# A change to a kernel

A Trainium2 kernel in raw Bass. Each change is traced through the code before it is run; then its result is given, and at the end why.

## The inputs

The reference program's inputs, by name, type and shape:

~~~text
x: float32 [128, 128, 2048]
itok_B_0_15: int32 [128]
itok_B_8_3872: int32 [128]
L0_cond_weights: float32 [16, 128, 128]
L1_cond_log_dt: float32 [128]
L1_cond_C: float32 [128, 64, 2]
L1_cond_log_A_real: float32 [128, 64]
L1_cond_A_imag: float32 [128, 64]
L1_cond_D: float32 [128]
~~~

## The kernel

This version passes the check below. Parts that the changes do not touch are left out, as marked.

~~~python
import concourse.bass as bass
from concourse import mybir
from contextlib import ExitStack
B, H, T = 128, 128, 2048
P = 128
N = 64
NCOND = 16
CHUNK = 256
NSEG = 2
SEG = T // NSEG
NCH = SEG // CHUNK
NBLK = SEG // P
BANK = 512
NQ = SEG // BANK
SLOTS = 4
GROUPS = H // SLOTS
AHEAD = 4
ROWS_FIRST = B + AHEAD
SETUP = 2, 4, 19, 20, 28, 29
ROW_GROUPS = (B - AHEAD) // SLOTS
PAD = 1024
PIECE = 256
COPIES = 16
KROW = P + CHUNK
ROUND = 12582912.0
LOG2E = 1.4426950408889634
LN2 = (0.693359375, -2.12194440e-4)
TWO_PI = (6.28125, 1.9350051879882812e-3, 3.019915981956752e-7)
INV_2PI = 0.15915494309189535
SIN_SCALE = 6.283185
EXP_POLY = [1 / 5040, 1 / 720, 1 / 120, 1 / 24, 1 / 6, 0.5, 1.0, 1.0]
HIGH, LOW = 17, 16
NEXP = HIGH + LOW
NTRIG = 2 * NEXP
COL_P1, COL_P2, COL_Q1, COL_Q2 = 0, HIGH, 2 * HIGH, 2 * HIGH + LOW
COL_M, COL_R, COL_DP = NTRIG, NTRIG + 2, NTRIG + 4
NCOL = NTRIG + 5
HS = 16
C_EYE, C_SWAP, C_ONES, C_TAU, C_OFF, C_EXP, C_DELTA = 0, 128, 256, 384, 384 + NTRIG, 384 + 2 * NTRIG, 384 + 2 * NTRIG + NEXP
NCONST = C_DELTA + CHUNK
def s4d_program(nc, x, cond, length, weights, log_dt, c_in, log_a_real, a_imag, d_in, const_in, out):
    fp32, fp32r, int32, uint8 = mybir.dt.float32, mybir.dt.float32r, mybir.dt.int32, mybir.dt.uint8
    ALU = mybir.AluOpType
    ACT = mybir.ActivationFunctionType
    x1_dram = [nc.dram_tensor(f"x1_scratch{i}", (B, H * SEG + PAD), fp32, kind="Internal").ap() for i in range(NSEG)]
    k_dram = nc.dram_tensor("k_scratch", (H, COPIES, 3 * KROW), fp32, kind="Internal").ap()
    b_dram = nc.dram_tensor("b_scratch", (H, P, 4 * P), fp32, kind="Internal").ap()
    edge_dram = nc.dram_tensor("edge_scratch", (H, P, B), fp32, kind="Internal").ap()
    ctx = ExitStack()
    with ctx:
        def sb(name, shape, dt=fp32):
            return ctx.enter_context(nc.sbuf_tensor(name, shape, dt))
        def sem(name):
            return ctx.enter_context(nc.semaphore(name))
        views = ExitStack()
        tile_r = [views.enter_context(nc.sbuf_tensor(f"tile_r{i}", [P, SEG], fp32r)) for i in range(SLOTS)]
# ... lines 57 to 60 left out
        row_x = [sb(f"row_x{i}", [P, SEG]) for i in range(SLOTS)]
# ... lines 62 to 65 left out
        w_all = sb("w_all", [P, NCOND, P])
        w_sel = [sb(f"w_sel{i}", [P, P]) for i in range(SLOTS)]
# ... lines 68 to 71 left out
        eye_r = sb("eye_r", [P, P], fp32r)
        cond_sb = sb("cond_sb", [1, NSEG * B], int32)
        len_i = sb("len_i", [P, 1], int32)
        len_f = sb("len_f", [P, 1])
        step_i = decay_cols[:, 0:T].bitcast(int32)
        mask = sb("mask", [P, T], uint8)
        table = sb("table", [P, H, NCOL])
        par = [sb(f"par{i}", [P, NCOL]) for i in range(SLOTS)]
        outer = sb("outer", [P, 2, CHUNK])
        e_mat = [sb(f"e_mat{i}", [P, CHUNK]) for i in range(SLOTS)]
        e_hi = [sb(f"e_hi{i}", [P, CHUNK], fp32r) for i in range(SLOTS)]
        e_lo = [sb(f"e_lo{i}", [P, CHUNK], fp32r) for i in range(SLOTS)]
        halves = sb("halves", [P, N])
        m_mat = [sb(f"m_mat{i}", [P, P]) for i in range(2)]
        r_mat = [sb(f"r_mat{i}", [P, P]) for i in range(SLOTS)]
        ck_all = sb("ck_all", [P, H, 2], fp32r)
        ck = [sb(f"ck{i}", [P, 2], fp32r) for i in range(2)]
        b_mat = [sb(f"b_mat{i}", [P, 2, 2, P], fp32r) for i in range(SLOTS)]
        b_hi, b_lo = [b[:, 0, :, :] for b in b_mat], [b[:, 1, :, :] for b in b_mat]
        k_rows = [sb(f"k_rows{i}", [COPIES, 3, KROW]) for i in range(2)]
        toep = [sb(f"toep{i}", [P, P]) for i in range(SLOTS)]
        t_hi = [sb(f"t_hi{i}", [P, CHUNK], fp32r) for i in range(SLOTS)]
        t_lo = [sb(f"t_lo{i}", [P, CHUNK], fp32r) for i in range(SLOTS)]
        state = [sb(f"state{i}", [P, P]) for i in range(NCH)]
        edge = [sb(f"edge{i}", [P, P]) for i in range(2)]
        s_hi = [sb(f"s_hi{i}", [P, P], fp32r) for i in range(NCH)]
        s_lo = [sb(f"s_lo{i}", [P, P], fp32r) for i in range(NCH)]
        set_up = ctx.enter_context(ExitStack())
        def early(name, shape):
            return set_up.enter_context(nc.sbuf_tensor(name, shape, fp32))
# ... lines 102 to 106 left out
        trig_arg = early("trig_arg", [P, 2, N])
        trig_out = early("trig_out", [P, 2, N])
        turned = early("turned", [P, 5, P])
        ar_t = early("ar_t", [P, H])
        f_t = early("f_t", [P, H])
        d_bc = early("d_bc", [P, H])
        ex_all = early("ex", [P, 5, HS * NEXP])
        ex, ex_i = [ex_all[:, i, :] for i in range(4)], ex_all[:, 4, :].bitcast(int32)
        tg = [early(f"tg{i}", [P, HS, NTRIG]) for i in range(2)]
        set_up.close()
        x_hi = [sb(f"x_hi{i}", [P, SEG], fp32r) for i in range(2)]
        x_lo = [sb(f"x_lo{i}", [P, SEG], fp32r) for i in range(2)]
        w_hi = [sb(f"w_hi{i}", [P, P], fp32r) for i in range(2)]
        w_lo = [sb(f"w_lo{i}", [P, P], fp32r) for i in range(2)]
        bank = [ctx.enter_context(nc.psum_tensor(f"bank{i}", [P, BANK], fp32)) for i in range(8)]
        y_bank, t_bank, s_bank, gen_bank, row_bank = bank[0:2], bank[2:4], bank[4:6], bank[6], bank[7]
        b_part = gen_bank[:, 0:CHUNK].rearrange("p (a n) -> p a n", a=2)
        k_part = gen_bank[:, CHUNK:2 * CHUNK]
        consts_in = sem("consts_in")
        pads_zeroed = sem("pads_zeroed")
        x_loaded = [sem(f"x_loaded{i}") for i in range(SLOTS)]
        w_in = sem("w_in")
        w_ready = sem("w_ready")
        eye_made = sem("eye_made")
        w_picked = sem("w_picked")
        x1_stored = [sem(f"x1_stored{i}") for i in range(SLOTS)]
        row_halved = sem("row_halved")
        row_split = sem("row_split")
        row_made = sem("row_made")
        row_taken = sem("row_taken")
        dve_step = sem("dve_step")
        pool_step = sem("pool_step")
        steps_made = sem("steps_made")
        base_arg = sem("base_arg")
        base_trig = sem("base_trig")
        base_done = sem("base_done")
        turned_done = sem("turned_done")
        turned_kept = sem("turned_kept")
        sin_arg = sem("sin_arg")
# ... lines 146 to 149 left out
        par_ready = sem("par_ready")
        e_ready = sem("e_ready")
        mats_ready = sem("mats_ready")
        gen_made = sem("gen_made")
        b_half = sem("b_half")
        b_stored = [sem(f"b_stored{i}") for i in range(SLOTS)]
# ... lines 156 to 158 left out
        e_split = sem("e_split")
        k_made = sem("k_made")
# ... lines 161 to 175 left out
        y_made = sem("y_made")
# ... lines 177 to 193 left out
        def row_groups(eng, group, *setup):
            group(0)
            for first, last, share in zip((1,) + SETUP, SETUP + (GROUPS,), setup + (None,)):
                with eng.Fori(first, last) as g:
                    group(g)
                if share:
                    share()
            for g in range(GROUPS, ROWS_FIRST // SLOTS):
                group(g)
        def channel_groups(eng, group):
            group(0, 0, True)
            with eng.Fori(1, ROW_GROUPS - 1) as g:
                group(g, 0, True)
            group(ROW_GROUPS - 1, 0, True)
            for g in range(ROW_GROUPS, GROUPS):
                group(g, 0, False)
            with eng.Fori(GROUPS, NSEG * GROUPS - 1) as g:
                group(g, 1, False)
            group(NSEG * GROUPS - 1, 1, False)
        def later(g, j, seg, d):
            k, gd = g * SLOTS + (j + d), g + (j + d) // SLOTS
            if isinstance(g, int):
                if k >= NSEG * H:
                    return None
                seg = k // H
            return seg, k, gd
        def states_before(seg, k):
            return k * NCH if seg == 0 else k * (NCH - 1) + H
        def splits_before(seg, k):
            return k * (NCH - 1) if seg == 0 else k * NCH - H
        def mats_before(seg, k):
            return k * 2 if seg == 0 else k + H
        def e_before(seg, k):
            return k * 3
        block = ctx.enter_context(nc.Block())
        NSETUP = 7
        @block.sync
        def _(sp):
            sp.dma_start(const[:, :], const_in).then_inc(w_in, 16)
            sp.dma_start(w_all[:, :, :], weights.rearrange("k c d -> c k d")).then_inc(w_in, 16)
            for dst, src in ((cond_sb[:, 0:B], cond.rearrange("(a b) -> a b", a=1)),
                             (cond_sb[:, B:2 * B], cond.rearrange("(a b) -> a b", a=1)),
# ... lines 236 to 238 left out
                sp.dma_start(dst, src).then_inc(consts_in, 16)
            sp.dma_start(d_bc[:, :], d_in.rearrange("(a h) -> a h", a=1).to_broadcast([P, H])).then_inc(consts_in, 16)
            def load_row(n, j, seg, b):
                if not (isinstance(n, int) and n < SLOTS):
                    sp.wait_ge(row_made, n * NQ - (SLOTS - 1) * NQ)
                sp.dma_start(row_x[j][:, :], x[bass.ds(b, 1), :, seg * SEG:(seg + 1) * SEG].rearrange("a c t -> (a c) t")).then_inc(x_loaded[j], 16)
            def rows(g, seg):
                for j in range(SLOTS):
                    n = g * SLOTS + j
                    load_row(n, j, seg, n if seg == 0 else n - B)
            def load_x1(seg, k, j, gd):
                if isinstance(k, int) and k % H == 0:
                    for i in range(SLOTS):
                        sp.wait_ge(x1_stored[i], 16 * (B // SLOTS) * (seg + 1))
                if not (isinstance(k, int) and k < SLOTS):
                    sp.wait_ge(x2_stored[j], gd * 16)
                sp.dma_start(tile[j], x1_dram[seg][:, bass.ds(k * SEG - seg * H * SEG, SEG)]).then_inc(x1_loaded[j], 16)
            def store_kernel(k, j):
                i = j % 2
                sp.wait_ge(k_ready, k + 1)
                sp.dma_start(k_dram[bass.ds(k, 1), :, :].rearrange("a s w -> (a s) w"), k_rows[i][:, :, :].rearrange("s n w -> s (n w)")).then_inc(k_stored[i], 16)
            def load_toeplitz(seg, k, j, gd):
                if seg == 0:
                    sp.wait_ge(k_stored[j % 2], gd * 32 + (j // 2 + 1) * 16)
                else:
                    sp.wait_ge(y_made, k * NQ - 3 * NQ)
                row = k_dram[bass.ds(k - seg * H, 1), 0:1, 0:1]
                for n, dst, first in ((1, t_hi[j][:, :].bitcast(fp32), 0), (2, t_lo[j][:, :].bitcast(fp32), 0), (0, toep[j][:, :], P)):
                    skewed = bass.AP(row.tensor, row.offset + (n * KROW + first), [[3 * KROW + P // COPIES, COPIES], [1, P // COPIES], [1, CHUNK - first]])
                    sp.dma_start(dst, skewed).then_inc(toep_loaded[j], 16)
            def store_x2(seg, k, j):
                sp.wait_ge(y_taken, k * NQ + NQ)
                sp.dma_start(out[:, bass.ds(k - seg * H, 1), seg * SEG:(seg + 1) * SEG].rearrange("b a t -> b (a t)"), tile[j]).then_inc(x2_stored[j], 16)
            def load_edge(k, j):
                i = j % 2
                if isinstance(k, int) and k < H + 2:
                    sp.wait_ge(edge_saved[i], 16 * (H // 2))
                else:
                    sp.wait_ge(s_split, k * NCH - (2 * NCH + H - 1))
                    sp.wait_ge(s_made, k * (NCH - 1) + (H + 1 - 2 * (NCH - 1)))
                sp.dma_start(edge[i][:, :], edge_dram[bass.ds(k - H, 1), :, :].rearrange("a n b -> (a n) b")).then_inc(edge_loaded[i], 16)
            def store_b(k, j):
                sp.wait_ge(b_ready, k + 1)
                sp.dma_start(b_dram[bass.ds(k, 1), :, :].rearrange("a s n -> (a s) n"), b_mat[j][:, :, :, :].bitcast(fp32).rearrange("s h a n -> s (h a n)")).then_inc(b_stored[j], 16)
            def load_b(k, j):
                if isinstance(k, int) and k < H + SLOTS:
                    sp.wait_ge(b_stored[j], 16 * GROUPS)
                sp.wait_ge(y_made, k * NQ - 3 * NQ)
                sp.dma_start(b_mat[j][:, :, :, :].bitcast(fp32).rearrange("s h a n -> s (h a n)"), b_dram[bass.ds(k - H, 1), :, :].rearrange("a s n -> (a s) n")).then_inc(b_loaded[j], 16)
            rows(0, 0)
            with sp.Fori(1, SETUP[-1] + 1) as g:
# ... lines 290 to 306 left out
            for n in range(ROWS_FIRST, ROWS_FIRST + 3):
                load_row(n, n % SLOTS, 1, n - B)
            def channels(g, seg, with_rows):
                for j in range(SLOTS):
                    k = g * SLOTS + j
                    after, then, third = (later(g, j, seg, d) for d in (1, 2, 3))
                    j1, j2, j3 = ((j + d) % SLOTS for d in (1, 2, 3))
                    if with_rows and not (isinstance(g, int) and k + 3 >= B - AHEAD):
                        load_row(k + ROWS_FIRST + 3, j3, 1, k + AHEAD + 3)
                    if then and then[0] == 0 and not (isinstance(k, int) and k == 0):
                        store_b(k + 2, j2)
                    if then:
                        load_toeplitz(then[0], k + 2, j2, then[2])
                    if then and then[0] == 1 and not (isinstance(k, int) and k < H):
                        load_edge(k + 2, j2)
                    if third and third[0] == 1:
                        load_b(k + 3, j3)
                    if third:
                        load_x1(third[0], k + 3, j3, third[2])
                    if seg == 0:
                        sp.wait_ge(s_ready, states_before(0, k) + NCH)
                        sp.dma_start(edge_dram[bass.ds(k, 1), :, :].rearrange("a n b -> (a n) b"), edge[j % 2][:, :]).then_inc(edge_saved[j % 2], 16)
                    if then and then[0] == 1 and isinstance(k, int) and k < H:
                        load_edge(k + 2, j2)
                    if third and third[0] == 0:
                        store_kernel(k + 3, j3)
                    store_x2(seg, k, j)
# ... lines 334 to 337 left out
        def _(pool):
            done = [0]
            def link(ins):
                done[0] += 1
                ins.then_inc(pool_step, 1)
                pool.wait_ge(pool_step, done[0])
            for i in range(2):
# ... lines 345 to 349 left out
            def bc(ap, k):
                return ap.unsqueeze(2).to_broadcast([P, HS, k])
            for q in range(H // HS):
                hs = slice(q * HS, (q + 1) * HS)
                w, r = tg[0][:, :, :], tg[1][:, :, :]
                link(pool.tensor_tensor(w, bc(f_t[:, hs], NTRIG), tau.unsqueeze(1).to_broadcast([P, HS, NTRIG]), ALU.mult))
                for last in (False, True):
                    link(pool.tensor_scalar(r, w, ROUND, -ROUND, ALU.add, ALU.add))
                    if last:
                        link(pool.tensor_tensor(table[:, hs, 0:NTRIG], w, r, ALU.subtract))
                    else:
                        link(pool.tensor_tensor(w, w, r, ALU.subtract))
                        link(pool.tensor_tensor(w, w, off.unsqueeze(1).to_broadcast([P, HS, NTRIG]), ALU.add))
                pool.sem_inc(sin_arg, 1)
            pool.wait_ge(sin_done, 2)
            pool.wait_ge(decay_done, 1)
            for q in range(H // HS):
                hs = slice(q * HS, (q + 1) * HS)
                for col, k0, k in ((COL_P1, 0, HIGH), (COL_P2, 0, HIGH), (COL_Q1, HIGH, LOW), (COL_Q2, HIGH, LOW)):
                    link(pool.tensor_tensor(table[:, hs, col:col + k], table[:, hs, col:col + k], decay[:, hs, k0:k0 + k], ALU.mult))
            link(pool.tensor_copy(table[:, :, COL_R], table[:, :, COL_P1 + HIGH - 1]))
            link(pool.tensor_scalar(table[:, :, COL_R + 1], table[:, :, COL_P2 + HIGH - 1], -1.0, None, ALU.mult))
            link(pool.tensor_scalar(table[:, :, COL_DP], d_bc[:, :], 1.0, None, ALU.add))
            pool.wait_ge(ck_split, 1)
            def make_e(seg, k, j):
                if not (isinstance(k, int) and k < SLOTS):
                    pool.wait_ge(y_made, k * NQ - 3 * NQ)
                    pool.wait_ge(e_ready, e_before(seg, k))
                if seg == 0:
                    pool.tensor_copy(ck[j % 2][:, :], ck_all[:, bass.ds(k, 1), :].rearrange("p a n -> p (a n)"))
                pool.tensor_copy(par[j][:, :], table[:, bass.ds(k - seg * H, 1), :].rearrange("p a k -> p (a k)")).then_inc(par_ready, 1)
                pool.wait_ge(par_ready, k + 1)
                for n, (p0, q0) in enumerate(((COL_P1, COL_Q1), (COL_P2, COL_Q2))):
                    pool.tensor_tensor(outer[:, n, :].rearrange("p (a b) -> p a b", b=LOW),
                                       par[j][:, p0:p0 + LOW].unsqueeze(2).to_broadcast([P, LOW, LOW]),
                                       par[j][:, q0:q0 + LOW].unsqueeze(1).to_broadcast([P, LOW, LOW]),
                                       ALU.mult).then_inc(e_ready, 1)
                pool.wait_ge(e_ready, e_before(seg, k) + 2)
                pool.tensor_tensor(e_mat[j][:, :], outer[:, 0, CHUNK - 1::-1], outer[:, 1, CHUNK - 1::-1], ALU.add).then_inc(e_ready, 1)
            for k in range(SLOTS):
                if k:
                    pool.wait_ge(e_ready, e_before(0, k))
                if k == 2:
                    pool.wait_ge(gen_made, 1)
                if k == 3:
                    pool.wait_ge(gen_made, 2)
                make_e(0, k, k)
            def split_row(m, j):
                i = j % 2
                pool.wait_ge(row_halved, m + 1)
                pool.tensor_tensor(w_lo[i][:, :], w_sel[j][:, :], w_hi[i][:, :].bitcast(fp32), ALU.subtract)
                for at in range(0, SEG, PIECE):
                    cols = slice(at, at + PIECE)
                    last = pool.tensor_tensor(x_lo[i][:, cols], row_x[j][:, cols], x_hi[i][:, cols].bitcast(fp32), ALU.subtract)
                last.then_inc(row_split, 1)
            for m in range(2):
                split_row(m, m)
            def channels(g, with_rows):
                for j in range(SLOTS):
                    make_e(0, g * SLOTS + j, j)
                    if with_rows or j < 2:
                        split_row(g * SLOTS + (j - 2), (j + 2) % SLOTS)
            with pool.Fori(1, ROW_GROUPS) as g:
                channels(g, True)
            for g in range(ROW_GROUPS, GROUPS):
                channels(g, False)
            with pool.Fori(GROUPS, NSEG * GROUPS) as g:
                for j in range(SLOTS):
                    make_e(1, g * SLOTS + j, j)
        @block.scalar
        def _(act):
            def base_sines():
                act.wait_ge(base_arg, 1)
                nc.scalar.activation(trig_out[:, :, :], trig_arg[:, :, :], ACT.Sin, scale=SIN_SCALE).then_inc(base_trig, 1)
            def pick_w(n, j):
                if isinstance(n, int) and n == 0:
                    act.wait_ge(w_ready, 1)
                if not (isinstance(n, int) and n < SLOTS):
                    act.wait_ge(row_made, n * NQ - (SLOTS - 1) * NQ)
                which = act.value_load(cond_sb[0:1, bass.ds(n, 1)], min_val=0, max_val=NCOND - 1)
                nc.scalar.activation(w_sel[j][:, :], w_all[:, bass.ds(which, 1), :].rearrange("c k d -> c (k d)"), ACT.Copy).then_inc(w_picked, 1)
            def halve_x(m, j, q):
                i, n, cols = j % 2, m + ROWS_FIRST, slice(q * BANK, (q + 1) * BANK)
                if q == 0:
                    act.wait_ge(row_made, n * NQ - NQ)
                    act.wait_ge(x_loaded[j], n * 4 + (16 - j * 4))
                nc.scalar.activation(x_hi[i][:, cols], row_x[j][:, cols], ACT.Copy)
            def condition_of(m):
                return act.value_load(cond_sb[0:1, bass.ds(m + ROWS_FIRST, 1)], min_val=0, max_val=NCOND - 1)
            def halve_w(m, j, which):
                w = w_all[:, bass.ds(which, 1), :].rearrange("c k d -> c (k d)")
                nc.scalar.activation(w_sel[j][:, :], w, ACT.Copy)
                nc.scalar.activation(w_hi[j % 2][:, :], w, ACT.Copy).then_inc(row_halved, 1)
            def take_row(n, j, q, from_bank):
                if q == 0 and not (isinstance(n, int) and n < SLOTS):
                    act.wait_ge(x1_stored[j], n * 4 - j * 4)
                act.wait_ge(row_made, n * NQ + (q + 1))
                nc.scalar.activation(row_y[j][:, q * BANK:(q + 1) * BANK], from_bank[:, :], ACT.Copy).then_inc(row_taken, 1)
            def store_row(n, j, seg, b):
                act.wait_ge(row_taken, n * NQ + NQ)
                act.dma_start(x1_dram[seg][bass.ds(b, 1), 0:H * SEG].rearrange("a (h t) -> (a h) t", t=SEG), row_y[j][:, :]).then_inc(x1_stored[j], 16)
            def rows(g):
                for j in range(SLOTS):
                    n = g * SLOTS + j
                    for q in range(NQ):
                        take_row(n, j, q, bank[(j % 2) * NQ + q])
                        if q == 0:
                            pick_w(n + 2, (j + 2) % SLOTS)
                    if isinstance(g, int) and g >= GROUPS:
                        store_row(n, j, 1, n - B)
                    else:
                        store_row(n, j, 0, n)
            def keep_parameters():
                act.wait_ge(turned_done, 5)
                for n, dst in enumerate((ar_t[:, :], f_t[:, :], table[:, :, COL_M], table[:, :, COL_M + 1])):
                    last = nc.scalar.activation(dst, bank[4][:, n * P:(n + 1) * P], ACT.Copy)
                last.then_inc(turned_kept, 1)
                nc.scalar.activation(ck_all[:, :, 0], bank[5][:, 0:P], ACT.Copy).then_inc(turned_kept, 1)
            def make_sines(half):
                act.wait_ge(sin_arg, H // HS)
                part = table[:, half * (H // 2):(half + 1) * (H // 2), 0:NTRIG]
                nc.scalar.activation(part, part, ACT.Sin, scale=SIN_SCALE).then_inc(sin_done, 1)
            def keep_b(k, j):
                act.wait_ge(gen_made, k + 1)
                act.wait_ge(k_made, k + 1)
                if not (isinstance(k, int) and k < SLOTS):
                    act.wait_ge(b_stored[j], k * 4 - j * 4)
                nc.scalar.activation(b_hi[j], b_part, ACT.Copy).then_inc(b_half, 1)
            def halve_e(seg, k, j):
                act.wait_ge(e_ready, e_before(seg, k) + 3)
                nc.scalar.activation(e_hi[j][:, :], e_mat[j][:, :], ACT.Copy).then_inc(e_half, 1)
            def first_matrices(k):
                for e in ((0, 1), (2,))[k]:
                    halve_e(0, e, e)
                keep_b(k, k)
            act.wait_ge(consts_in, 16 * (NSETUP + 1))
            act.wait_ge(w_in, 32)
            nc.scalar.activation(eye_r[:, :], eye, ACT.Copy).then_inc(eye_made, 1)
            pick_w(0, 0)
            pick_w(1, 1)
            row_groups(act, rows, base_sines, keep_parameters, lambda: make_sines(0), lambda: make_sines(1), lambda: first_matrices(0), lambda: first_matrices(1))
            def keep_u(k, j, q):
                act.wait_ge(u_made, k * NQ + (q + 1))
                blocks = t_bank[q][:, :].rearrange("s (k b) -> s k b", b=B)
                nc.scalar.activation(u_odd[j % 2][:, 2 * q:2 * q + 2, :], blocks[:, 1::2, :], ACT.Copy)
                nc.scalar.activation(u_hi[j % 2][:, 4 * q:4 * q + 4, :], blocks, ACT.Copy).then_inc(u_half, 1)
            def keep_s(seg, k, j, c):
                made = states_before(seg, k) + c
                act.wait_ge(s_made, made)
                if c == NCH and not (isinstance(k, int) and k < 2):
                    act.wait_ge(edge_saved[j % 2], k * 8 - j % 2 * 8)
                dst = edge[j % 2] if c == NCH else state[c]
                nc.scalar.activation(dst[:, :], s_bank[j % 2][:, (c - 1) * P:c * P], ACT.Copy).then_inc(s_ready, 1)
                if c < NCH:
                    act.wait_ge(s_ready, made)
                    nc.scalar.activation(s_hi[c][:, :], state[c][:, :], ACT.Copy).then_inc(s_half, 1)
            def halve_edge(k, j, gd):
                act.wait_ge(edge_loaded[j % 2], gd * 32 + (j // 2 + 1) * 16 - 16 * H // 2)
                act.wait_ge(y_made, k * NQ)
                nc.scalar.activation(s_hi[0][:, :], edge[j % 2][:, :], ACT.Copy).then_inc(s_half, 1)
            keep_b(2, 2)
            for q in range(NQ):
                keep_u(0, 0, q)
            for q in range(NQ):
                halve_x(0, 0, q)
            halve_w(0, 0, condition_of(0))
            def channels(g, seg, with_rows):
                for j in range(SLOTS):
                    k = g * SLOTS + j
                    j1, j3 = (j + 1) % SLOTS, (j + 3) % SLOTS
                    after, third = later(g, j, seg, 1), later(g, j, seg, 3)
                    next_row = with_rows and not (isinstance(g, int) and k + 1 >= B - AHEAD)
                    if next_row:
                        for q in range(NQ):
                            halve_x(k + 1, j1, q)
                        which = condition_of(k + 1)
                    if seg == 1:
                        halve_edge(k, j, g)
                    keep_s(seg, k, j, 1)
                    if next_row:
                        halve_w(k + 1, j1, which)
                    keep_s(seg, k, j, 2)
                    if third:
                        halve_e(third[0], k + 3, j3)
                    for q in range(NQ):
                        if after:
                            keep_u(k + 1, j1, q)
                    keep_s(seg, k, j, 3)
                    if with_rows:
                        take_row(k + ROWS_FIRST, j, 0, row_bank)
                    if third and third[0] == 0:
                        keep_b(k + 3, j3)
                    if seg == 0:
                        keep_s(seg, k, j, NCH)
                    if with_rows:
                        take_row(k + ROWS_FIRST, j, 1, row_bank)
                        store_row(k + ROWS_FIRST, j, 1, k + AHEAD)
            channel_groups(act, channels)
        @block.vector
        def _(dve):
            done = [0]
            def link(ins):
                done[0] += 1
                ins.then_inc(dve_step, 1)
                dve.wait_ge(dve_step, done[0])
            v = nc.vector
            dve.wait_ge(w_in, 32)
            v.tensor_tensor(w_all[:, :, :], w_all[:, :, :], eye.unsqueeze(1).to_broadcast([P, NCOND, P]), ALU.add).then_inc(w_ready, 1)
            dve.wait_ge(consts_in, 16 * (NSETUP + 1))
            link(v.tensor_copy(len_f[:, :], len_i[:, :]))
# ... lines 560 to 574 left out
            link(v.tensor_scalar(w1, w0, ROUND, -ROUND, ALU.add, ALU.add))
            v.tensor_tensor(trig_arg[:, 1, :], w0, w1, ALU.subtract).then_inc(base_arg, 1)
            e4 = [e[:, 0:N] for e in ex]
            link(v.tensor_copy(e4[0], ar))
# ... lines 579 to 587 left out
            def complex_mult(o_re, o_im, a_re, a_im, b_re, b_im, conj=False):
                link(v.tensor_tensor(w0, a_re, b_re, ALU.mult))
                link(v.tensor_tensor(w1, a_im, b_im, ALU.mult))
                link(v.tensor_tensor(o_re, w0, w1, ALU.add if conj else ALU.subtract))
                link(v.tensor_tensor(w0, a_im, b_re, ALU.mult))
                link(v.tensor_tensor(w1, a_re, b_im, ALU.mult))
                link(v.tensor_tensor(o_im, w0, w1, ALU.subtract if conj else ALU.add))
# ... lines 595 to 612 left out
            dve.wait_ge(turned_kept, 2)
            v.tensor_tensor(ck_all[:, :, 1], bank[5][:, 0:P], ck_all[:, :, 0].bitcast(fp32), ALU.subtract).then_inc(ck_split, 1)
            for q in range(H // HS):
                hs = slice(q * HS, (q + 1) * HS)
# ... lines 617 to 619 left out
            dve.sem_inc(decay_done, 1)
            def mats(seg, k, j):
                i, p = j % 2, par[j]
                dve.wait_ge(par_ready, k + 1)
                if seg == 0 and not (isinstance(k, int) and k < 2):
                    dve.wait_ge(gen_made, k - 1)
                if not (isinstance(k, int) and k < 4):
                    dve.wait_ge(y_made, k * NQ - 3 * NQ)
                def pairs(dst, col):
                    return v.tensor_tensor(dst[:, :].rearrange("p (a n) -> p a n", a=2), halves[:, :].unsqueeze(1).to_broadcast([P, 2, N]),
                                           p[:, col:col + 2].unsqueeze(2).to_broadcast([P, 2, N]), ALU.mult)
                pairs(r_mat[j], COL_R).then_inc(mats_ready, 1)
                if seg == 0:
                    pairs(m_mat[i], COL_M).then_inc(mats_ready, 1)
            def keep_k(k, j):
                i = j % 2
                dve.wait_ge(gen_made, k + 1)
                if not (isinstance(k, int) and k < 2):
                    dve.wait_ge(k_stored[i], k * 8 - i * 8)
                v.scalar_tensor_tensor(k_rows[i][:, 0, 0:CHUNK], delta[0:COPIES, CHUNK - 1::-1], par[j][0:COPIES, COL_DP:COL_DP + 1],
                                       k_part[0:COPIES, :], ALU.mult, ALU.add).then_inc(k_made, 1)
            def halve_k(k, j):
                row = k_rows[j % 2]
                dve.wait_ge(k_made, k + 1)
                v.tensor_copy(row[:, 1, 0:CHUNK].bitcast(fp32r), row[:, 0, 0:CHUNK]).then_inc(k_half, 1)
            def split_k(k, j):
                row = k_rows[j % 2]
                dve.wait_ge(k_half, k + 1)
                v.tensor_tensor(row[:, 2, 0:CHUNK].bitcast(fp32r), row[:, 0, 0:CHUNK], row[:, 1, 0:CHUNK], ALU.subtract).then_inc(k_ready, 1)
            def split_b(k, j):
                dve.wait_ge(b_half, k + 1)
                v.tensor_tensor(b_lo[j], b_part, b_hi[j].bitcast(fp32), ALU.subtract).then_inc(b_ready, 1)
            def split_e(k, j):
                dve.wait_ge(e_half, k + 1)
                v.tensor_tensor(e_lo[j][:, :], e_mat[j][:, :], e_hi[j][:, :].bitcast(fp32), ALU.subtract).then_inc(e_split, 1)
            def split_u(k, j, q):
                dve.wait_ge(u_half, k * NQ + (q + 1))
                blocks = slice(4 * q, 4 * q + 4)
                v.tensor_tensor(u_lo[j % 2][:, blocks, :], t_bank[q][:, :].rearrange("s (k b) -> s k b", b=B),
                                u_hi[j % 2][:, blocks, :].bitcast(fp32), ALU.subtract).then_inc(u_ready, 1)
            def split_s(seg, k, j, c):
                dve.wait_ge(s_half, splits_before(seg, k) + (c + seg))
                whole = edge[j % 2] if c == 0 else state[c]
                v.tensor_tensor(s_lo[c][:, :], whole[:, :], s_hi[c][:, :].bitcast(fp32), ALU.subtract).then_inc(s_split, 1)
            def take_y(seg, k, j, q):
                dve.wait_ge(y_made, k * NQ + (q + 1))
                dve.sem_inc(y_seen, 1)
                cols = slice(q * BANK, (q + 1) * BANK)
                v.copy_predicated(tile[j][:, cols], mask[:, seg * SEG + q * BANK:seg * SEG + (q + 1) * BANK], y_bank[q][:, :]).then_inc(y_taken, 1)
            dve.wait_ge(pads_zeroed, 2)
            for k in range(2):
                mats(0, k, k)
                split_e(k, k)
            for k in range(3):
                keep_k(k, k)
# ... lines 675 to 677 left out
                if k == 0:
                    mats(0, 2, 2)
                    split_e(2, 2)
            for q in range(NQ):
                split_u(0, 0, q)
            def channels(g, seg, with_rows):
                for j in range(SLOTS):
                    k = g * SLOTS + j
                    j1, j3 = (j + 1) % SLOTS, (j + 3) % SLOTS
                    after, third = later(g, j, seg, 1), later(g, j, seg, 3)
                    makes = third and third[0] == 0
                    if seg == 1:
                        split_s(seg, k, j, 0)
                    split_s(seg, k, j, 1)
                    if third:
                        mats(third[0], k + 3, j3)
                    split_s(seg, k, j, 2)
                    if third:
                        split_e(k + 3, j3)
                    for q in range(NQ):
                        if after:
                            split_u(k + 1, j1, q)
                    split_s(seg, k, j, 3)
                    if makes:
                        keep_k(k + 3, j3)
                    take_y(seg, k, j, 0)
                    if makes:
                        halve_k(k + 3, j3)
                        split_b(k + 3, j3)
                        split_k(k + 3, j3)
                    take_y(seg, k, j, 1)
            channel_groups(dve, channels)
        @block.tensor
        def _(pe):
            mm = nc.tensor.matmul
            pe.wait_ge(w_in, 32)
            def turn_parameters():
                pe.wait_ge(base_done, 1)
                for n in range(5):
                    nc.tensor.transpose(bank[4 + n // 4][:, (n % 4) * P:(n % 4 + 1) * P], turned[:, n, :], eye).then_inc(turned_done, 1)
            def row_product(n, j, q, to_bank):
                if q == 0:
                    pe.wait_ge(x_loaded[j], n * 4 + (16 - j * 4))
                    pe.wait_ge(w_picked, n + 1)
                if not (isinstance(n, int) and n < 2):
                    pe.wait_ge(row_taken, n * NQ + (q + 1 - 2 * NQ))
                mm(to_bank[:, :], w_sel[j][:, :], row_x[j][:, q * BANK:(q + 1) * BANK], start=True, stop=True).then_inc(row_made, 1)
            def rows(g):
                for j in range(SLOTS):
                    for q in range(NQ):
                        row_product(g * SLOTS + j, j, q, bank[(j % 2) * NQ + q])
            def turn(k, j, q):
                if not (isinstance(k, int) and k == 0):
                    pe.wait_ge(u_ready, k * NQ + (q - 1))
                for n in range(4):
                    at = (4 * q + n) * P
                    ins = nc.tensor.transpose(t_bank[q][:, n * P:(n + 1) * P].bitcast(fp32r), tile_r[j][:, at:at + P], eye_r[:, :])
                ins.then_inc(u_made, 1)
            def make_mats(k, j):
                i = j % 2
                pe.wait_ge(e_ready, e_before(0, k) + 3)
                pe.wait_ge(mats_ready, mats_before(0, k) + 2)
                pe.wait_ge(e_split, k + 1)
                if not (isinstance(k, int) and k == 0):
                    pe.wait_ge(b_ready, k)
                split_mm(k_part, ck[i][:, 0:1].to_broadcast([P, P]), ck[i][:, 1:2].to_broadcast([P, P]), e_hi[j][:, :], e_lo[j][:, :], start=True, stop=True)
                for p in range(2):
                    ins = mm(b_part[:, p, :], e_mat[j][:, p * P:(p + 1) * P], m_mat[i][:, :], start=True, stop=True)
                ins.then_inc(gen_made, 1)
            def split_mm(to, w_hi, w_lo, m_hi, m_lo, start, stop):
                mm(to, w_hi, m_hi, start=start, stop=False, skip_group_check=True)
                mm(to, w_hi, m_lo, start=False, stop=False, skip_group_check=True)
                return mm(to, w_lo, m_hi, start=False, stop=stop, skip_group_check=True)
            def row_in_parts(m, j, q):
                i, cols = j % 2, slice(q * BANK, (q + 1) * BANK)
                if q == 0:
                    pe.wait_ge(row_split, m + 1)
                pe.wait_ge(row_taken, m * NQ + (ROWS_FIRST * NQ + q))
                split_mm(row_bank[:, :], w_hi[i][:, :], w_lo[i][:, :], x_hi[i][:, cols], x_lo[i][:, cols], start=True, stop=True).then_inc(row_made, 1)
            def drive(seg, k, j):
                i, n = j % 2, NCH - seg
                if seg == 0:
                    pe.wait_ge(b_ready, k + 1)
                else:
                    pe.wait_ge(b_loaded[j], k * 4 + (16 - j * 4 - 4 * H))
                pe.wait_ge(u_ready, k * NQ + NQ)
# ... lines 764 to 769 left out
                if seg == 0:
                    ins.then_inc(s_made, 1)
            def advance(seg, k, j, c):
                if c == 0:
                    pe.wait_ge(edge_loaded[j % 2], k * 8 + (16 - j % 2 * 8 - 8 * H))
                    whole = edge[j % 2]
                else:
                    pe.wait_ge(s_ready, states_before(seg, k) + c)
                    whole = state[c]
                mm(s_bank[j % 2][:, c * P:(c + 1) * P], r_mat[j][:, :], whole[:, :], start=False, stop=True, skip_group_check=True).then_inc(s_made, 1)
            def chunk_columns(c):
                return y_bank[c // 2][:, (c % 2) * CHUNK:(c % 2 + 1) * CHUNK]
            def from_chunk(k, j, c):
                i, y = j % 2, chunk_columns(c)
                split_mm(y, u_hi[i][:, 2 * c, :], u_lo[i][:, 2 * c, :], t_hi[j][:, CHUNK - 1::-1], t_lo[j][:, CHUNK - 1::-1], start=(c % 2 == 0), stop=False)
                mm(y[:, P:CHUNK], u_odd[i][:, c, :], toep[j][:, P - 1::-1], start=False, stop=True, skip_group_check=True)
            def from_state(seg, k, j, c):
                pe.wait_ge(s_split, splits_before(seg, k) + (c + seg))
                ins = split_mm(chunk_columns(c), s_hi[c][:, :], s_lo[c][:, :], e_hi[j][:, CHUNK - 1::-1], e_lo[j][:, CHUNK - 1::-1], start=False, stop=True)
                if c % 2:
                    ins.then_inc(y_made, 1)
            def channels(g, seg, with_rows):
                for j in range(SLOTS):
                    k = g * SLOTS + j
                    j1, j3 = (j + 1) % SLOTS, (j + 3) % SLOTS
                    after, third = later(g, j, seg, 1), later(g, j, seg, 3)
                    drive(seg, k, j)
                    if seg == 1:
                        pe.wait_ge(mats_ready, mats_before(1, k) + 1)
                    pe.wait_ge(toep_loaded[j], k * 12 + (48 - j * 12))
                    pe.wait_ge(e_split, k + 1)
                    for c in range(NCH):
                        if c >= 1 - seg and c < NCH - seg:
                            advance(seg, k, j, c)
                        if c % 2 == 0 and not (isinstance(k, int) and k == 0):
                            pe.wait_ge(y_taken, k * NQ + (c // 2 - 1))
                        from_chunk(k, j, c)
                        if c == 2 and third and third[0] == 0:
                            make_mats(k + 3, j3)
                        if c - 1 >= 1 - seg:
                            from_state(seg, k, j, c - 1)
                        if c == 0 and after:
                            pe.wait_ge(x1_loaded[j1], after[2] * 16 + 16)
                            for q in range(NQ):
                                turn(k + 1, j1, q)
                        if with_rows and c % 2:
                            row_in_parts(k, j, c // 2)
                    from_state(seg, k, j, NCH - 1)
            row_groups(pe, rows, None, turn_parameters, None, None, lambda: make_mats(0, 0), lambda: make_mats(1, 1))
            make_mats(2, 2)
            pe.wait_ge(turned_kept, 2)
            pe.wait_ge(row_taken, ROWS_FIRST * NQ)
            pe.wait_ge(x1_loaded[0], 16)
            pe.wait_ge(eye_made, 1)
# ... lines 824 to 826 left out
_INS = ["x", "itok_B_0_15", "itok_B_8_3872", "L0_cond_weights", "L1_cond_log_dt", "L1_cond_C",
# ... lines 828 to 842 left out
def kernel(**inputs):
# ... lines 844 to 848 left out
    for name, a in [(n, np.ascontiguousarray(inputs[n])) for n in _INS] + [("constants", _constants(np))]:
        arrays[f"in_{name}"] = a
        args.append(nc.dram_tensor(f"in_{name}", a.shape, mybir.dt.from_np(a.dtype), kind="ExternalInput").ap())
    out = nc.dram_tensor("out_0", (B, H, T), mybir.dt.float32, kind="ExternalOutput").ap()
# ... lines 853 to 856 left out
~~~

## The check

Each version is built for the chip and then run in the instruction-level simulator with its race detector on. The run must end, and the outputs must be finite and agree with the reference within bounds. A version can fail by a data race, a semaphore race, a deadlock, NaN or inf, wrong values, a read of memory that it has not written, or a refusal by the build. The simulator fills memory that was never written with NaN and refuses most reads of bytes that still belong to an earlier tile.

## Change 1, to the kernel above

~~~diff
--- before.py
+++ after.py
@@ -85,7 +85,7 @@
         m_mat = [sb(f"m_mat{i}", [P, P]) for i in range(2)]
         r_mat = [sb(f"r_mat{i}", [P, P]) for i in range(SLOTS)]
         ck_all = sb("ck_all", [P, H, 2], fp32r)
-        ck = [sb(f"ck{i}", [P, 2], fp32r) for i in range(2)]
+        ck = [sb(f"ck{i}", [P, 2], fp32r) for i in range(SLOTS)]
         b_mat = [sb(f"b_mat{i}", [P, 2, 2, P], fp32r) for i in range(SLOTS)]
         b_hi, b_lo = [b[:, 0, :, :] for b in b_mat], [b[:, 1, :, :] for b in b_mat]
         k_rows = [sb(f"k_rows{i}", [COPIES, 3, KROW]) for i in range(2)]
@@ -116,6 +116,7 @@
         set_up.close()
         x_hi = [sb(f"x_hi{i}", [P, SEG], fp32r) for i in range(2)]
         x_lo = [sb(f"x_lo{i}", [P, SEG], fp32r) for i in range(2)]
+        w_all_hi = sb("w_all_hi", [P, NCOND, P], fp32r)
         w_hi = [sb(f"w_hi{i}", [P, P], fp32r) for i in range(2)]
         w_lo = [sb(f"w_lo{i}", [P, P], fp32r) for i in range(2)]
         bank = [ctx.enter_context(nc.psum_tensor(f"bank{i}", [P, BANK], fp32)) for i in range(8)]
@@ -130,6 +131,7 @@
         eye_made = sem("eye_made")
         w_picked = sem("w_picked")
         x1_stored = [sem(f"x1_stored{i}") for i in range(SLOTS)]
+        w_halved = sem("w_halved")
         row_halved = sem("row_halved")
         row_split = sem("row_split")
         row_made = sem("row_made")
@@ -373,10 +375,12 @@
             pool.wait_ge(ck_split, 1)
             def make_e(seg, k, j):
                 if not (isinstance(k, int) and k < SLOTS):
-                    pool.wait_ge(y_made, k * NQ - 3 * NQ)
+                    pool.wait_ge(gen_made, k - 3 if seg == 0 else H)
+                    pool.wait_ge(k_made, k - 3 if seg == 0 else H)
+                    pool.wait_ge(e_split, k - 3)
                     pool.wait_ge(e_ready, e_before(seg, k))
                 if seg == 0:
-                    pool.tensor_copy(ck[j % 2][:, :], ck_all[:, bass.ds(k, 1), :].rearrange("p a n -> p (a n)"))
+                    pool.tensor_copy(ck[j][:, :], ck_all[:, bass.ds(k, 1), :].rearrange("p a n -> p (a n)"))
                 pool.tensor_copy(par[j][:, :], table[:, bass.ds(k - seg * H, 1), :].rearrange("p a k -> p (a k)")).then_inc(par_ready, 1)
                 pool.wait_ge(par_ready, k + 1)
                 for n, (p0, q0) in enumerate(((COL_P1, COL_Q1), (COL_P2, COL_Q2))):
@@ -389,26 +393,26 @@
             for k in range(SLOTS):
                 if k:
                     pool.wait_ge(e_ready, e_before(0, k))
-                if k == 2:
-                    pool.wait_ge(gen_made, 1)
-                if k == 3:
-                    pool.wait_ge(gen_made, 2)
                 make_e(0, k, k)
+            pool.wait_ge(w_halved, 1)
             def split_row(m, j):
-                i = j % 2
+                i, n = j % 2, m + ROWS_FIRST
+                which = pool.value_load(cond_sb[0:1, bass.ds(n, 1)], min_val=0, max_val=NCOND - 1)
+                pool.wait_ge(row_made, n * NQ - NQ)
+                whole, half = (a[:, bass.ds(which, 1), :].rearrange("c k d -> c (k d)") for a in (w_all, w_all_hi))
+                pool.tensor_copy(w_hi[i][:, :], half)
+                pool.tensor_tensor(w_lo[i][:, :], whole, half.bitcast(fp32), ALU.subtract)
                 pool.wait_ge(row_halved, m + 1)
-                pool.tensor_tensor(w_lo[i][:, :], w_sel[j][:, :], w_hi[i][:, :].bitcast(fp32), ALU.subtract)
                 for at in range(0, SEG, PIECE):
                     cols = slice(at, at + PIECE)
                     last = pool.tensor_tensor(x_lo[i][:, cols], row_x[j][:, cols], x_hi[i][:, cols].bitcast(fp32), ALU.subtract)
                 last.then_inc(row_split, 1)
-            for m in range(2):
-                split_row(m, m)
+            split_row(0, 0)
             def channels(g, with_rows):
                 for j in range(SLOTS):
                     make_e(0, g * SLOTS + j, j)
-                    if with_rows or j < 2:
-                        split_row(g * SLOTS + (j - 2), (j + 2) % SLOTS)
+                    if with_rows or j < 3:
+                        split_row(g * SLOTS + (j - 3), (j + 1) % SLOTS)
             with pool.Fori(1, ROW_GROUPS) as g:
                 channels(g, True)
             for g in range(ROW_GROUPS, GROUPS):
@@ -433,13 +437,9 @@
                 if q == 0:
                     act.wait_ge(row_made, n * NQ - NQ)
                     act.wait_ge(x_loaded[j], n * 4 + (16 - j * 4))
-                nc.scalar.activation(x_hi[i][:, cols], row_x[j][:, cols], ACT.Copy)
-            def condition_of(m):
-                return act.value_load(cond_sb[0:1, bass.ds(m + ROWS_FIRST, 1)], min_val=0, max_val=NCOND - 1)
-            def halve_w(m, j, which):
-                w = w_all[:, bass.ds(which, 1), :].rearrange("c k d -> c (k d)")
-                nc.scalar.activation(w_sel[j][:, :], w, ACT.Copy)
-                nc.scalar.activation(w_hi[j % 2][:, :], w, ACT.Copy).then_inc(row_halved, 1)
+                ins = nc.scalar.activation(x_hi[i][:, cols], row_x[j][:, cols], ACT.Copy)
+                if q == NQ - 1:
+                    ins.then_inc(row_halved, 1)
             def take_row(n, j, q, from_bank):
                 if q == 0 and not (isinstance(n, int) and n < SLOTS):
                     act.wait_ge(x1_stored[j], n * 4 - j * 4)
@@ -477,6 +477,8 @@
                 nc.scalar.activation(b_hi[j], b_part, ACT.Copy).then_inc(b_half, 1)
             def halve_e(seg, k, j):
                 act.wait_ge(e_ready, e_before(seg, k) + 3)
+                if not (isinstance(k, int) and k < SLOTS):
+                    act.wait_ge(y_made, k * NQ - 3 * NQ)
                 nc.scalar.activation(e_hi[j][:, :], e_mat[j][:, :], ACT.Copy).then_inc(e_half, 1)
             def first_matrices(k):
                 for e in ((0, 1), (2,))[k]:
@@ -510,30 +512,28 @@
             keep_b(2, 2)
             for q in range(NQ):
                 keep_u(0, 0, q)
+            nc.scalar.activation(w_all_hi[:, :, :], w_all[:, :, :], ACT.Copy).then_inc(w_halved, 1)
             for q in range(NQ):
                 halve_x(0, 0, q)
-            halve_w(0, 0, condition_of(0))
             def channels(g, seg, with_rows):
                 for j in range(SLOTS):
                     k = g * SLOTS + j
                     j1, j3 = (j + 1) % SLOTS, (j + 3) % SLOTS
                     after, third = later(g, j, seg, 1), later(g, j, seg, 3)
                     next_row = with_rows and not (isinstance(g, int) and k + 1 >= B - AHEAD)
+                    if seg == 1:
+                        halve_edge(k, j, g)
+                    if third:
+                        halve_e(third[0], k + 3, j3)
                     if next_row:
                         for q in range(NQ):
                             halve_x(k + 1, j1, q)
-                        which = condition_of(k + 1)
-                    if seg == 1:
-                        halve_edge(k, j, g)
                     keep_s(seg, k, j, 1)
-                    if next_row:
-                        halve_w(k + 1, j1, which)
+                    if after:
+                        keep_u(k + 1, j1, 0)
                     keep_s(seg, k, j, 2)
-                    if third:
-                        halve_e(third[0], k + 3, j3)
-                    for q in range(NQ):
-                        if after:
-                            keep_u(k + 1, j1, q)
+                    if after:
+                        keep_u(k + 1, j1, 1)
                     keep_s(seg, k, j, 3)
                     if with_rows:
                         take_row(k + ROWS_FIRST, j, 0, row_bank)
@@ -688,18 +688,18 @@
                     makes = third and third[0] == 0
                     if seg == 1:
                         split_s(seg, k, j, 0)
-                    split_s(seg, k, j, 1)
-                    if third:
-                        mats(third[0], k + 3, j3)
-                    split_s(seg, k, j, 2)
                     if third:
                         split_e(k + 3, j3)
-                    for q in range(NQ):
-                        if after:
-                            split_u(k + 1, j1, q)
-                    split_s(seg, k, j, 3)
+                        mats(third[0], k + 3, j3)
+                    split_s(seg, k, j, 1)
+                    if after:
+                        split_u(k + 1, j1, 0)
+                    split_s(seg, k, j, 2)
+                    if after:
+                        split_u(k + 1, j1, 1)
                     if makes:
                         keep_k(k + 3, j3)
+                    split_s(seg, k, j, 3)
                     take_y(seg, k, j, 0)
                     if makes:
                         halve_k(k + 3, j3)
@@ -740,7 +740,7 @@
                 pe.wait_ge(e_split, k + 1)
                 if not (isinstance(k, int) and k == 0):
                     pe.wait_ge(b_ready, k)
-                split_mm(k_part, ck[i][:, 0:1].to_broadcast([P, P]), ck[i][:, 1:2].to_broadcast([P, P]), e_hi[j][:, :], e_lo[j][:, :], start=True, stop=True)
+                split_mm(k_part, ck[j][:, 0:1].to_broadcast([P, P]), ck[j][:, 1:2].to_broadcast([P, P]), e_hi[j][:, :], e_lo[j][:, :], start=True, stop=True)
                 for p in range(2):
                     ins = mm(b_part[:, p, :], e_mat[j][:, p * P:(p + 1) * P], m_mat[i][:, :], start=True, stop=True)
                 ins.then_inc(gen_made, 1)
~~~

### Trace

1. The hunks, in order.
- `ck` grows from 2 to 4 slots of [P, 2] fp32r.
- New SBUF tensor `w_all_hi` [P, 16, 128] fp32r, declared after `set_up.close()`; new semaphore `w_halved`.
- `make_e` (Pool): the `y_made` wait gives way to `gen_made`, `k_made`, `e_split` waits; `ck[j]`.
- Pool prologue loses two `gen_made` waits, gains `w_halved`; `split_row` loads `which`, waits `row_made`, writes `w_hi` and `w_lo`; rows shift to `j - 3`.
- `halve_x` increments `row_halved` at the last q; `halve_w` and `condition_of` go.
- `halve_e` gains a `y_made` wait.
- ACT fills `w_all_hi`; ACT and DVE `channels` are reordered.
- `make_mats` reads `ck[j]`.

2. Space and aliasing. `w_all_hi` is 16·128·4 = 8192 bytes per partition. The freed early tensors include `ex` (5·528·4 = 10560), `tg` (2·16·66·4 = 8448), `turned` 2560 and 2560 more: at least 24128. After the close come `x_hi`/`x_lo` 16384, `w_all_hi` 8192, `w_hi`/`w_lo` 2048: 26624 against 18432 before. Lines 57 to 71 and 102 to 106 are partly left out, so the total cannot be formed. Is the fill of `w_all_hi` ordered after the last early access? It follows `keep_b(2, 2)`, whose `gen_made >= 3` sits behind `e_ready`, the finished `table`, `decay_done` and `sin_done`. The early users are upstream of those.

3. Readers of `w_all_hi`. Pool waits `w_halved >= 1` before `split_row(0, 0)`. `w_all` was finished at `w_ready`, waited by ACT in `pick_w(0, 0)`, and `cond_sb` at `consts_in`, waited by ACT; both reach Pool through `w_halved`. The `w_lo` subtract reads `w_all` and `w_all_hi`, not the `w_hi` just copied. `w_hi[i]` was last read by `row_in_parts(m - 2)`, which ends at `row_made` = 2(m+130)+2 = 2m+262; the wait is `n*NQ - NQ` = 2(m+132)-2 = 2m+262. Equal. The rows split are 0, then 1 to 120 for g = 1..30, then 121 to 123 for g = 31, j < 3: 124 rows, matching `B - AHEAD`.

4. `ck[j]` and `e_mat[j]`, rewritten by `make_e(k)`. Previous readers belong to channel k-4: `make_mats(k-4)` ends at `gen_made` = k-3; `split_e(k-4)` at `e_split` = k-3, and it follows `e_half`, which covers `halve_e(k-4)`. Both waits are now present. The removed prologue waits guarded only the 2-slot `ck`.

5. `par[j]`, rewritten by `make_e(k)` with `pool.tensor_copy(par[j][:, :], table[...])`. Readers of the previous content: Pool's outer products (covered by `e_ready >= 3k`), `keep_k(k-4)` (segment 0, `k_made >= k-3`), and `mats(k-4)`, whose `pairs` reads `p[:, col:col + 2]` and increments `mats_ready`. Does anything order `mats(k-4)` before this write?
- k-4 in segment 0 and k < 128: `gen_made >= k-3` means `make_mats(k-4)` ran, and it waited `mats_ready >= 2(k-4)+2`, both `pairs`. Closed.
- k = 128..131: `gen_made >= 128` follows `mats_ready >= 256`, covering `mats(124..127)`.
- k = 132: the previous content is channel 128's. The waits are `gen_made >= 128`, `k_made >= 128`, `e_split >= 129`, `e_ready >= 396`.

6. Following k = 132. `mats(1, 128, 0)` runs in DVE channel 125. The new order is `split_e(k + 3, j3)` and then `mats(third[0], k + 3, j3)`. `split_e(128)` raises `e_split` to 129 before `mats(128)` is issued, so that wait says nothing of `mats(128)`. `k_made` = 128 comes from `keep_k(127)` in channel 124 and `gen_made` = 128 from `make_mats(127)` in PE channel 124; neither rests on channel 125's `mats`. `e_ready >= 396` comes from `make_e(131)`, which waited only `e_split >= 128`. Pool never waits on `mats_ready`. The removed wait `y_made >= 2k-6` = 258 meant PE had finished channel 128, after `pe.wait_ge(mats_ready, mats_before(1, k) + 1)` = 257, the count of `mats(128)`. That was the ordering line, and it is gone.

7. Is Pool ready at that moment? `make_e(129..131)` need `e_split` >= 126..128 and `gen_made`, `k_made` >= 128, all reached in channel 124. In segment 1 Pool has no `split_row` in between, so it arrives at `make_e(132)` and stops on `e_split >= 129`. When that fires, its first instruction is the `par[0]` copy (no `ck` copy for seg 1), while DVE goes on to `mats(128)`, whose waits `par_ready >= 129` and `y_made >= 250` are already met (`halve_e(128)` waited 250). The Trainium skill, in "Trainium Architecture — The Big Picture", says engines synchronise only through semaphores. The write of `par[0]` and the read of `par[0][:, COL_R:COL_R+2]` are unordered. The same holds for k = 200 (`mats(196)`) and k = 255 (`mats(251)`).

8. Could a deadlock come first? Pool's order is `split_row(0)`, `make_e(4)`, `split_row(1)`, `make_e(5)`.
- `make_e(4)` needs counts of 1, met in the set-up.
- `split_row(1)` needs `row_made >= 264` (set-up total 132·2) and `row_halved >= 2` from ACT channel 0, after `halve_e(3)`: `e_ready >= 12`, `y_made >= 0`.
- Generally `split_row(m)` follows `make_e(m+3)`, needing `gen_made`, `k_made` >= m, made in channel m-4. ACT channel m-1 does `halve_e(m+2)` with `y_made >= 2m-2`, the end of PE channel m-2, then `halve_x(m)`. PE needs `row_split >= m+1` only in channel m.
- DVE `mats(k+3)` at the head of channel k waits `gen_made >= k+2` (PE channel k-1) and `y_made >= 2k`. Both are past.
- `keep_k(k+3)` now precedes `split_s(3)`: `make_mats(k+3)` is issued at c = 2 after `advance(2)` and before `from_state(1)`; it needs `mats_ready`, `e_split` from the head of the DVE channel and `b_ready >= k+3` from channel k-1. `y_taken >= 2k` at c = 2 comes from channel k-1.
- `keep_u(k+1, 0)` needs `turn` at c = 0, which does not wait on `keep_s(2)`.
No cycle appears.

9. Remaining overwrites. `e_hi[j]`: `halve_e(k)` waits `y_made >= 2k-6`, the end of channel k-4, and `e_lo[j]` follows through `e_half`. `u_hi[j1 % 2]`: `keep_u(k+1)` waits `u_made`, from PE channel k, after channel k-1's matmuls in the PE's completion order. `x_hi`: `row_made >= 2m+262` covers PE's reads and, through `row_split`, Pool's. `t_bank[0]` and `t_bank[1]` are different banks and `split_u` waits `u_half`. `keep_k` against `keep_b` on `gen_bank`: `keep_b` waits `k_made >= k+1`. `drive` is partly left out.

10. Weighing. Segment 0 closes on the printed waits. The space total is open but partly offset by the freed tensors, and Pool's fp32r write to `w_lo` and its dynamic slices are of kinds `split_row` and `make_e` already issue, a small build risk. The fault of steps 6 and 7 lacks ordering on every schedule from k = 132 on. The forecast is a data race on `par[0]`, between Pool's copy in `make_e(1, 132, 0)` and DVE's read in `mats(1, 128, 0)`.

Verdict before the run: it fails with a data race (chance of passing: 4 in 100).

### Result

The version failed with a data race.

~~~text
RaceCondition: Single-core race (core 0)
WRITE(par0) without proper synchronization with prior op READ(par0) which is DVE instruction #2062, but this WRITE is only synchronized with DVE instructions through #2061.
Prior Instruction I-5349 : DVE TensorTensor wait:S[y_made]>=250 out=[dt.float32@r_mat0_set:[[128, 128], [1, 128]]] in=[dt.float32@halves_set:[[64, 128], [0, 2], [1, 64]], dt.float32@par0_set+68:[[71, 128], [1, 2], [0, 64]]] op=AluOpType.mult  update:S[mats_ready]++1
Current Instruction I-1688 :  PL TensorCopy out=[dt.float32@par0_set:[[71, 128], [1, 71]]] in=[dt.float32@table_set:R[Pool_tmp_1695][[9088, 128], [1, 71]]]  update:S[par_ready]++1
~~~

## Trying a fix

Steps 5 to 7 found it: I-5349 is `mats` reading `par0` (offset 68 is COL_R), #2062; its `y_made` >= 250 is channel 128's. I-1688 is `make_e`'s copy, synchronized only through #2061. Pool must wait for channel k-4's `mats_ready`: 257 at k = 132.

~~~diff
--- before.py
+++ after.py
@@ -379,4 +379,5 @@
                     pool.wait_ge(k_made, k - 3 if seg == 0 else H)
                     pool.wait_ge(e_split, k - 3)
+                    pool.wait_ge(mats_ready, mats_before(seg, k - 3))
                     pool.wait_ge(e_ready, e_before(seg, k))
                 if seg == 0:
~~~

The count is 2k - 6 in segment 0 and k + 125 in segment 1, so 257 at k = 132 and 380 at k = 255: exactly through `mats(k-4)`. At k = 128 to 131, `gen_made` >= 128 already implies 256. `mats(k-4)` is issued in DVE channel k-7 and needs no later `make_e`, so no cycle arises. No space is added. The main risk is a hidden fault in segment 1, whose printed overwrites otherwise close. Chance of passing: 90 in 100.

The patched version passed the check.

The pass confirms that Pool's copy is now ordered after `mats(k-4)`, in the simulator and not on a chip. It is a cure and keeps the change. At k = 128 to 130 the counts 253 to 255 reach past `mats(k-4)`, harmlessly, since `gen_made` >= 128 already implies 256. In segment 0 the wait repeats what `gen_made` gives, so a wait only in segment 1 would order as much.

## Why change 1 failed

The rule comes from the code: a wait covers only what is ordered before the increment that it counts, on the engine that raises it or through the waits which that engine has passed. Before the change, `make_e`'s `y_made` wait protected `par[j]`, because PE reached that count only after its own wait on `mats_ready`.

A chip is exposed too (not run): "Trainium Architecture — The Big Picture" in the Trainium skill says engines synchronise only through semaphores, so `r_mat[0]` could take channel 132's columns.

The trace in hindsight. Steps 6 and 7 decided it, and they hold. Step 8 has two slips that leave its conclusion standing. The count `gen_made >= k+2` comes from `make_mats(k + 1)`, issued in PE channel k-2, not k-1. `halve_e(3)` has no `y_made` wait at all, since k < `SLOTS` skips it. Step 2 could not form the space total because lines were left out, and step 9 noted `drive` as partly left out. The result settles the open build doubts: the version built with `w_all_hi` and Pool's new copy into `w_hi`. The patched version, differing only in one added wait on Pool, supports step 8's finding of no cycle in the simulator.

To carry over. When a buffer-reuse wait is replaced by narrower waits, list every reader of the slot and check, per segment, that each read is ordered before an increment actually waited on, directly or through another engine's wait. Recheck this after reordering calls on the reader's engine, since an increment covers no read that its engine issues after it; a counter that stops in segment 1 covers no read made after its last increment.
